# A change to a kernel

A Trainium2 kernel in raw Bass. Each change is traced through the code before it is run; then its result is given, and at the end why.

## The inputs

From the reference program:

~~~python
kernel_name = 'mk_xattn_seq_d1_seqx_r2_1ab7d9'
_drawn_inputs = setup_inputs
def setup_inputs(seed: int=0):
    np.random.seed(seed)
    _w = jnp.asarray
    def _rec_inputs():
        import jax
        import jax.numpy as jnp
        _rk = jax.random.key(seed)
        x = -0.000125 + 0.9999 * jax.random.normal(jax.random.fold_in(_rk, 1), (4, 1024, 1024), jnp.float32)
        _lenS = 1024 - jax.random.randint(jax.random.fold_in(_rk, 7), (4,), 0, max(1, 1024 // 4) + 1, jnp.int32)
        _lenS2 = 2048 - jax.random.randint(jax.random.fold_in(_rk, 8), (4,), 0, max(1, 2048 // 4) + 1, jnp.int32)
        _ctx_1024P = jax.random.normal(jax.random.fold_in(_rk, 11), (4, 16, 512), jnp.float32)
        _ctx_1024c = jax.random.dirichlet(jax.random.fold_in(_rk, 511), 0.3 * jnp.ones((16,), jnp.float32), (4, 2048))
        _ctx_1024t = jnp.einsum('bsk,bkd->bsd', _ctx_1024c, _ctx_1024P)
        _ctx_1024t = _ctx_1024t * jax.lax.rsqrt(jnp.mean(jnp.square(_ctx_1024t)) + 1e-12) * 0.953939
        ctx_1024 = 4.13588e-05 + 0.999923 * (_ctx_1024t + 0.3 * jax.random.normal(jax.random.fold_in(_rk, 611), (4, 2048, 512), jnp.float32))
        return (x, ctx_1024)
    x, ctx_1024 = _rec_inputs()
    def _L0_xattn_setup():
        import jax, jax.numpy as jnp
        import numpy as np
        EPS = 1e-06
        def _rmsnorm(x, w):
            var = jnp.mean(jnp.square(x), axis=-1, keepdims=True)
            return x * jax.lax.rsqrt(var + EPS) * w
        key = jax.random.key(seed)
        ks = jax.random.split(key, 6)
        B, N, M = (4, 2048, 1024)
        d_model, memory_dim = (1024, 512)
        hidden_states = jax.random.normal(ks[0], (B, N, d_model), dtype=jnp.float32)
        memory = jax.random.normal(ks[1], (B, M, memory_dim), dtype=jnp.float32)
        W_mem = jax.random.normal(ks[2], (d_model, memory_dim), dtype=jnp.float32) / np.sqrt(memory_dim)
        W_gate = jax.random.normal(ks[3], (d_model, 2 * d_model), dtype=jnp.float32) / np.sqrt(2 * d_model)
        b_gate = jax.random.normal(ks[4], (d_model,), dtype=jnp.float32) * 0.01
        norm_w = jnp.ones((d_model,), dtype=jnp.float32)
        return {'hidden_states': hidden_states, 'memory': memory, 'W_mem': W_mem, 'W_gate': W_gate, 'b_gate': b_gate, 'norm_w': norm_w}
    _L0_xattn_all = _L0_xattn_setup()
    _L0_xattn_in = {k: v for k, v in _L0_xattn_all.items() if k in ('W_mem', 'W_gate', 'b_gate', 'norm_w')}
    del _L0_xattn_all
    return {'x': x, 'ctx_1024': ctx_1024, 'L0_xattn_W_mem': _L0_xattn_in['W_mem'], 'L0_xattn_W_gate': _L0_xattn_in['W_gate'], 'L0_xattn_b_gate': _L0_xattn_in['b_gate'], 'L0_xattn_norm_w': _L0_xattn_in['norm_w']}
def setup_inputs(seed=0):
    import zlib
    import numpy as np
    out = dict(_drawn_inputs(seed))
    spreads = {'L0_xattn_norm_w': (1.0, 0.2)}
    factors = {'L0_xattn_b_gate': 50.71}
    for name, (base, spread) in spreads.items():
        noise = np.random.default_rng([zlib.crc32(name.encode()), seed]).standard_normal(out[name].shape)
        drawn = base * np.exp(spread * noise) if base else spread * noise
        out[name] = jnp.asarray(drawn.astype(out[name].dtype))
    for name, factor in factors.items():
        out[name] = (out[name] * factor).astype(out[name].dtype)
    return out
~~~

## The kernel

This version passes the check below. Parts that the changes do not touch are left out, as marked.

~~~python
from contextlib import ExitStack
import concourse.bass as bass
from concourse import mybir
ALU = mybir.AluOpType
ACT = mybir.ActivationFunctionType
AX_X = mybir.AxisListType.X
F32 = mybir.dt.float32
F32R = mybir.dt.float32r
P = 128
NQ = 4
SQ = 32
BANK = 512
# ... lines 13 to 15 left out
def build(nc, x, mem, w_mem, w_gate, b_gate, norm_w, out):
# ... lines 17 to 41 left out
    with ExitStack() as ctx:
# ... lines 43 to 50 left out
        F = sb("region_f", [P, 48 * KW], F32)
# ... lines 52 to 221 left out
        zt_t, z_sum, z_hi, z_ready = sem("zt_t"), sem("z_sum"), sem("z_hi"), sem("z_ready")
# ... lines 223 to 225 left out
        mt_t, mt_sum, mt_hi, mt_ready = sem("mt_t"), sem("mt_sum"), sem("mt_hi"), sem("mt_ready")
# ... lines 227 to 229 left out
        uq_sum, uq_hi, uq_ready = sem("uq_sum"), sem("uq_hi"), sem("uq_ready")
# ... lines 231 to 300 left out
        def _(sp):
# ... lines 302 to 489 left out
            for b in range(NB):
# ... lines 491 to 541 left out
                for i in range(1, UPB):
# ... lines 543 to 548 left out
                    if i == 3:
                        if b < NB - 1:
                            sp.wait_ge(mt_t, 4 * (H + 3))
# ... lines 552 to 555 left out
                    if i == UPB - 2:
# ... lines 557 to 563 left out
                        if b < NB - 1:
                            sp.wait_ge(mt_t, 4 * (H + 3) + 2)
# ... lines 566 to 568 left out
            sp.wait_ge(mt_t, 4 * (w_turn(HC) + 1))
            sp.wait_ge(ca_t, 2)
            load_am(1)
            sp.dma_start(c_nw, norm_w.rearrange("(a d) -> a d", a=1).to_broadcast([P, D])).then_inc(nw_loaded, 16)
            store_am(NB - 1, UPB - 1)
            sp.wait_ge(ca_ready, NGROUP)
            load_zx(1, 1)
            def load_xres(p):
                sp.dma_start(c_xres.rearrange("p (u d) -> p u d", u=2),
                             x_rows[bass.ds(p * (2 * P), 2 * P), :].rearrange("(u p) d -> p u d", u=2)
                             ).then_inc(xres_loaded, 16)
            load_xres(0)
            sp.wait_ge(am_stored, 64 * NUNIT)
            def pair_out(p, par, ahead=True, am_ahead=True):
                sp.wait_ge(fused_done, p * 2)
                load_xres(p)
                if ahead:
                    sp.wait_ge(gc_ev, p * NGEV)
                    load_zx(p + 1, 1 - par)
                if am_ahead:
                    sp.wait_ge(ca_t, p * 2 + 4)
                    load_am(p + 2)
                for u in range(2):
                    store_out(p - 1, 1 - par, u)
            sp.wait_ge(ca_t, 4)
            load_am(2)
            pair_out(1, 1)
            with sp.Fori(1, NPAIR // 2 - 1) as i:
                for par in range(2):
                    pair_out(i * 2 + par, par)
            pair_out(NPAIR - 2, 0, am_ahead=False)
            pair_out(NPAIR - 1, 1, ahead=False, am_ahead=False)
            store_out(NPAIR - 1, 1, 0)
            for n, h in enumerate((1, 0)):
                sp.wait_ge(out_ready, NUNIT + n)
                sp.dma_start(out_rows[ROWS - P:ROWS, BANK * h:BANK * (h + 1)], quad(c_u[1], 1, h)
                             ).then_inc(out_stored[1][1], 16)
            for u in range(2):
                sp.wait_ge(out_stored[0][u], 16 * (NPAIR // 2))
                sp.wait_ge(out_stored[1][u], 16 * (NPAIR // 2 + u))
        @block.gpsimd
        def _(pool):
            nc.gpsimd.memset(m_half[:], -0.5).then_inc(const_ready, 1)
            nc.gpsimd.memset(norm_eps[:], RMS_EPS).then_inc(const_ready, 1)
            pool.wait_ge(const_ready, 2)
            def w_sums(H, *ids):
                b11, b21, b12, b22, t1, t2, t3, t4 = w_blocks(H)
                for n in ids:
                    if n == 1:
                        if H == HG:
                            pool.wait_ge(wc_loaded, 16 * 4)
                        else:
                            pool.wait_ge(mt_t, 4 * (w_turn(H) + 1))
                        a, b, dst = b12, b11, t1
                    elif n == 2:
                        pool.wait_ge(mt_sum, 4 * H + 1)
                        a, b, dst = b22, t1, t2
                    elif n == 3:
                        a, b, dst = b22, b12, t3
                    else:
                        pool.wait_ge(mt_sum, 4 * H + 3)
                        pool.wait_ge(mt_ready, NPROD * H + 1)
                        a, b, dst = b21, t2, t4
                    nc.gpsimd.tensor_tensor(dst, a, b, ALU.subtract).then_inc(mt_sum, 1)
            def q_sums(L):
                raw, sums = q_area(L)
                a11, a12, a21, a22 = (raw[:, CB * k:CB * (k + 1)] for k in range(4))
                s1, s3, s2, s4 = (sums[:, CB * k:CB * (k + 1)] for k in range(4))
                pool.wait_ge(uq_loaded[L % 2], 16 * (L // 2 + 1))
                if L == 1:
                    pool.wait_ge(z_ev, NPAIR * NEV)
                nc.gpsimd.tensor_tensor(s1, a21, a22, ALU.add).then_inc(uq_sum, 1)
                nc.gpsimd.tensor_tensor(s3, a11, a21, ALU.subtract).then_inc(uq_sum, 1)
                pool.wait_ge(uq_sum, 4 * L + 1)
                nc.gpsimd.tensor_tensor(s2, s1, a11, ALU.subtract).then_inc(uq_sum, 1)
                pool.wait_ge(uq_sum, 4 * L + 3)
                nc.gpsimd.tensor_tensor(s4, a12, s2, ALU.subtract).then_inc(uq_sum, 1)
            def q_lo(L, *ids):
                for n in ids:
                    pool.wait_ge(uq_hi, 3 * L + n)
# ... lines 649 to 655 stand in the diff
            for b in range(NB):
                H, L = 2 * b, LPB * b
                if b == 0:
                    q_sums(1)
                    q_lo(1, 1, 2, 3)
                    q_sums(2)
                    q_lo(2, 1, 2, 3)
                    q_sums(3)
                    q_lo(3, 1, 2, 3)
                else:
                    q_lo(L, 3)
                    q_lo(L + 1, 1, 2, 3)
                    q_sums(L + 2)
                    q_lo(L + 2, 1, 2, 3)
                    q_sums(L + 3)
                    q_lo(L + 3, 1, 2, 3)
                    w_sums(H + 1, 4)
                for l in (4, 5):
                    q_sums(L + l)
                    q_lo(L + l, 1, 2, 3)
                w_sums(H + 2, 1, 2, 3, 4)
                if b < NB - 1:
                    q_sums(L + 6)
                    q_lo(L + 6, 1, 2)
                    q_sums(L + 7)
                else:
                    w_sums(H + 3, 4)
            def inverse_root(p, u):
                pool.wait_ge(sq_done, p * 2 + (u + 1))
                nc.gpsimd.tensor_tensor(mean_sq[:, u:u + 1], sq_mean[:, u:u + 1], norm_eps[:], ALU.add
                                        ).then_inc(var_done, 1)
                pool.wait_ge(var_done, p * 2 + (u + 1))
                nc.gpsimd.tensor_tensor(rstd[:, u:u + 1], mean_sq[:, u:u + 1], m_half[:], ALU.pow
                                        ).then_inc(rstd_done, 1)
            def pair_pool(p, par):
                for u in range(2):
                    inverse_root(p, u)
            with pool.Fori(0, NPAIR // 2 - 1) as i:
                for par in range(2):
                    pair_pool(i * 2 + par, par)
            pair_pool(NPAIR - 2, 0)
            def last_root(u, first, second):
                a, b = (sum_part[:, 2 * u + h:2 * u + h + 1] for h in (u, 1 - u))
                pool.wait_ge(sq_done, NUNIT - 2 + first)
                nc.gpsimd.tensor_tensor(mean_sq[:, u:u + 1], a, norm_eps[:], ALU.add).then_inc(var_done, 1)
                pool.wait_ge(sq_done, NUNIT - 2 + second)
                pool.wait_ge(var_done, NUNIT - 2 + 2 * u + 1)
                nc.gpsimd.tensor_tensor(mean_sq[:, u:u + 1], mean_sq[:, u:u + 1], b, ALU.add).then_inc(var_done, 1)
                pool.wait_ge(var_done, NUNIT - 2 + 2 * u + 2)
                nc.gpsimd.tensor_tensor(rstd[:, u:u + 1], mean_sq[:, u:u + 1], m_half[:], ALU.pow
                                        ).then_inc(rstd_done, 1)
            last_root(0, 1, 3)
            last_root(1, 2, 4)
        @block.scalar
        def _(act):
            def split_w(t):
                for n in range(2):
                    src, hi, _ = w_piece(t, n)
                    nc.scalar.copy(hi, src).then_inc(w_hi, 1)
            def split_tile(k, t):
                act.wait_ge(g_tile_t[k], t + 1)
                nc.scalar.copy((a_xt, a_xt1)[k][:, HI, t, :], g_slot(k, t)).then_inc(g_tile_hi[k], 1)
            def split_half(half):
                n = DT // 2 * BANK
                nc.scalar.copy(a_xt[:, HI, DT // 2 * half:DT // 2 * (half + 1), :].rearrange("p t n -> p (t n)"),
                               a_tf[:, n * half:n * (half + 1)]).then_inc(xt_hi, 1)
            def evacuate(k, c):
                if c == 0 and k > 1:
                    act.wait_ge(block_stored, 16 * k)
                act.wait_ge(q_done, k * CT + c + 1)
                if k < GB:
                    nc.scalar.copy(a_wc[k][:, c], bank[CT * k + c][:]).then_inc(q_ready, 1)
                else:
                    nc.scalar.copy(a_q[:, :, c, :], bank[c][:].rearrange("p (u n) -> p u n", u=TPB)
                                   ).then_inc(q_ready, 1)
            def w7_split(i, src):
                nc.scalar.copy(z_w[i][:, HI], quarter(src)).then_inc(w7_hi, 1)
            for h, (lo, hi) in enumerate(LEAD):
                for t in range(lo, hi):
                    split_tile(0, t)
# ... lines 736 to 801 left out
            def w_hi_of(H, *ids):
                for n in ids:
                    if n in (2, 3, 5, 7):
                        act.wait_ge(mt_sum, 4 * H + {2: 1, 3: 2, 5: 3, 7: 4}[n])
                    elif H == HG:
                        act.wait_ge(wc_loaded, 16 * 4)
                    else:
                        act.wait_ge(mt_t, 4 * w_turn(H) + {1: 1, 4: 2, 6: 4}[n])
                    if H == 0:
                        act.wait_ge(z_prod, LAST_PAIR + (1, 1, 2, 2, 4, 6, 6)[n - 1])
                    elif H == 1:
                        act.wait_ge(z_prod, LAST_PAIR + NPROD)
                    elif H % 2 == 0:
                        act.wait_ge(s_prod[n], GPB * (H // 2))
                    else:
                        act.wait_ge(av_done, (UPB * (H // 2) - 1) * MB + (n - 1) // 2 + 1)
                    nc.scalar.copy(c_w[w_region(H)][n - 1][:, HI].rearrange("p t n -> p (t n)"), w_product(H, n)
                                   ).then_inc(mt_hi, 1)
            def q_hi(L, *ids):
                b, l = divmod(L, LPB)
                for n in ids:
                    if n == 1:
                        act.wait_ge(uq_loaded[L % 2], 16 * (L // 2 + 1))
                    elif n == 2:
                        act.wait_ge(uq_sum, 4 * (L + 1))
                    last_use = s_prod[(4, 5, 7)[n - 1]]
                    if b == 0 and l < 2:
                        act.wait_ge(z_prod, LAST_PAIR + ((2, 4, 4), (5, 5, 5))[l][n - 1])
                    elif l == 0:
                        if n < 3:
                            act.wait_ge(last_use, GPB * b)
                        else:
                            act.wait_ge(av_done, UPB * b * MB)
                    elif l == 1:
                        act.wait_ge(av_done, UPB * b * MB - (3, 1, 0)[n - 1])
                    elif l == 2 and n == 2 and b > 0:
                        act.wait_ge(av_done, UPB * b * MB)
                    else:
                        act.wait_ge(last_use, GPB * b + (0, 0, 1, 2, 5, 6)[l])
                    nc.scalar.copy(left_group(L, n)[:, HI], q_group(L, n)).then_inc(uq_hi, 1)
# ... lines 842 to 847 left out
            def seed_b(b, h, k):
                act.wait_ge(s_prod[1], gemm(b, h, k) + 1)
                _, _, s_cb, _ = s_bank[k % 2]
                if b == 0 and h == 0 and k == 0:
                    act.wait_ge(z_ev, (NPAIR - 1) * NEV + EV_C21)
                if b > 0 and h == 0 and k == 0:
                    act.wait_ge(pt_ready, UPB * b * MB)
                nc.scalar.copy(s_cb, s_bank[k % 2][0]).then_inc(copy_b, 1)
            def keep_22(b, h, k):
                G = gemm(b, h, k)
                act.wait_ge(s_prod[2], G + 1)
                if G >= 2:
                    act.wait_ge(p_stored[k % 2][1], 16 * (G // 2))
                if G == 0:
                    act.wait_ge(uq_ready, 3)
                if b > 0 and h == 0 and k == 0:
                    act.wait_ge(pt_t, UPB * b * MB)
                if b > 0 and h == 0 and k == 1:
                    act.wait_ge(mt_t, 4 * (2 * b + 2))
                nc.scalar.copy(quad(s_out[k % 2], 1, 1), s_bank[k % 2][3]).then_inc(copy_22, 1)
            def keep_12(b, h, k):
                G = gemm(b, h, k)
                act.wait_ge(s_prod[3], G + 1)
                if G >= 2:
                    act.wait_ge(p_stored[k % 2][0], 16 * (G // 2))
                nc.scalar.copy(quad(s_out[k % 2], 0, 1), s_bank[k % 2][0]).then_inc(copy_12, 1)
            def exps(b, h, k, u):
                act.wait_ge(neg_ready[u], gemm(b, h, k) + 1)
                unit = 2 * pair_of(b, h, k) + u
                nc.scalar.activation(unit_tile(s_out[k % 2], u), bank_pair[2 * (k % 2) + 1 - u][:], ACT.Exp,
                                     bias=neg_max[:, UPB * h + unit:UPB * h + unit + 1], scale=SCALE,
                                     accum_out=half_sum[:, UPB * h + unit:UPB * h + unit + 1]).then_inc(exp_done[u], 1)
                if h:
                    nc.scalar.activation(weight[:, unit:unit + 1], neg_max[:, unit:unit + 1], ACT.Exp,
                                         bias=neg_max[:, UPB + unit:UPB + unit + 1], scale=-1.0).then_inc(wt_exp, 1)
            def scores_act(b, h, k, fill):
                seed_b(b, h, k)
                if h and k == 0:
                    mn_hi_of(b, 0)
                keep_22(b, h, k)
                fill(0)
                keep_12(b, h, k)
                if k:
                    exps(b, h, k - 1, 1)
                elif h:
                    exps(b, 0, PPB - 1, 1)
                fill(1)
                exps(b, h, k, 0)
            def pt_hi_of(b, i, g):
                A = UPB * b + i
                act.wait_ge(pt_t, A * MB + g + 1)
                if i > 0:
                    act.wait_ge(av_done, (A - 1) * MB + g + 1)
                elif g < MB - 1:
                    act.wait_ge(s_prod[5], GPB * (b + 1) - 1)
                else:
                    act.wait_ge(s_prod[7], GPB * (b + 1))
                nc.scalar.copy(b_pt(HI, g), ps_t[g % 2]).then_inc(pt_hi, 1)
            def first_half(b, i):
                A = UPB * b + i
                act.wait_ge(av_done, A * MB + 2)
                act.wait_ge(wt_step, NWT * (PPB * b + i // 2 + 1))
                if A > 0:
                    act.wait_ge(am_stored, 64 * A)
                col = am_unit(0, i)
                nc.scalar.activation(am_out[:], am_bank[i % 2][0], ACT.Copy, scale=weight[:, col:col + 1]
                                     ).then_inc(first_part, 1)
            def products_act(b, i, early=lambda: None, late=lambda: None, following=True):
                if i == 0:
                    pt_hi_of(b, 0, 2)
                pt_hi_of(b, i, 3)
                if i == 0:
                    pt_hi_of(b, 1, 0)
                if i == 0:
                    exps(b, 1, PPB - 1, 1)
                early()
                if following and i > 0:
                    pt_hi_of(b, i + 1, 0)
                if following:
                    pt_hi_of(b, i + 1, 1)
# ... lines 928 to 935 stand in the diff
                def fill(n):
                    if b == 0:
                        if k == 0:
                            q_hi(L + 1, *((1,), (2, 3))[n])
                        if k in (1, 2):
                            q_hi(L + k + 1, *((1, 2), (3,))[n] if k == 2 else ((1,), (2, 3))[n])
                        if k > 0:
                            w_hi_of(H + 1, *(((), (1,)), ((), (2,)), ((3, 4), (5, 6, 7)))[k - 1][n])
                        return
                    if k == 0 and n == 0:
                        q_hi(L, 3)
                    if k < 3:
                        q_hi(L + k + 1, *((1, 2), (3,))[n])
                        if n == 1:
                            w_hi_of(H + 1, 2 * k + 1, 2 * k + 2)
                    elif n == 1:
                        w_hi_of(H + 1, 7)
                return fill
            def fill_second(b, k):
                L = LPB * b
                def fill(n):
                    if k in (1, 2):
                        q_hi(L + 3 + k, *((1, 2), (3,))[n])
                        if n == 1:
                            mn_hi_of(b, k + 1)
                    elif k == 0:
                        if n == 1:
                            mn_hi_of(b, 1)
                    else:
                        pt_hi_of(b, 0, n)
                return fill
            def split_at(par, n, p):
                nc.scalar.copy((at_12, at_s, at_22)[n - 1][par][:, HI], atf_group(p, n)).then_inc(ca_hi, 1)
            def fill_early(b, i):
                H = 2 * b
                def early():
                    if i in (2, 3):
                        w_hi_of(H + 2, 2 * i - 3, 2 * i - 2)
                    if i == 4:
                        w_hi_of(H + 2, 5, 6, 7)
                return early
            def fill_late(b, i):
                def late():
                    if i == UPB - 2 and b < NB - 1:
                        q_hi(LPB * (b + 1), 1, 2)
                return late
            for b in range(NB):
                for k in range(PPB):
                    scores_act(b, 0, k, fill_first(b, k))
                for k in range(PPB):
                    scores_act(b, 1, k, fill_second(b, k))
                for i in range(UPB - 1):
                    products_act(b, i, fill_early(b, i), fill_late(b, i))
                if b < NB - 1:
                    products_act(b, UPB - 1, following=False)
            pt_hi_of(NB - 1, UPB - 1, 3)
            act.wait_ge(ca_t, 2)
            split_at(0, 1, 0)
            act.wait_ge(ca_sum, 4)
            split_at(0, 2, 0)
            w_hi_of(HC, 1, 2)
            first_half(NB - 1, UPB - 1)
            w_hi_of(HC, 3, 4)
            def seed_z(p):
                act.wait_ge(gz_prod, p * NPROD + 1)
                nc.scalar.copy(zb[:], za[:]).then_inc(gz_seed, 1)
            def gate(p, par, u, h, ev):
                act.wait_ge(gz_ev, p * NGEV + ev)
                v = quad(c_gate[par], u, h)
                nc.scalar.activation(v, v, ACT.Sigmoid).then_inc(gate_done, 1)
            def copy_c(p, product, dst, ps):
                act.wait_ge(gc_prod, p * NPROD + product)
                nc.scalar.copy(dst, ps[:]).then_inc(gc_copy, 1)
            def square(p, par, u, wait=True):
                act.wait_ge(fused_done, p * 2 + (u + 1))
                if u or wait:
                    act.wait_ge(sq_done, p * 2 + u)
                nc.scalar.activation(c_square, unit_tile(c_u[par], u), ACT.Square, scale=float(D) ** -0.5,
                                     accum_out=sq_mean[:, u:u + 1]
                                     ).then_inc(sq_done, 1)
# ... lines 1016 to 1042 left out
            w_hi_of(HC, 5, 6, 7)
# ... lines 1044 to 1068 left out
        def _(dve):
# ... lines 1070 to 1278 left out
            def w_transpose(H, j, halves=(0, 1)):
# ... lines 1280 to 1282 left out
                for kh in halves:
# ... lines 1284 to 1289 left out
                    if H == 1 and j == 1:
                        dve.wait_ge(mt_t, 4 * t + 2)
                    if H % 2 == 0 and H > 0:
                        dve.wait_ge(mn_ready, MB * (H // 2))
                    nc.vector.transpose(w_blocks(H)[2 * j + kh].rearrange("p (t b i) -> p t b i", t=CH, i=SQ),
                                        src[:, CH * kh:CH * (kh + 1)]).then_inc(mt_t, 1)
            def w_sums(H, *ids):
                b11, b21, b12, b22, t1, t2, t3, t4 = w_blocks(H)
                for n in ids:
                    if n == 1:
                        dve.wait_ge(mt_t, 4 * (w_turn(H) + 1))
                        a, b, dst = b12, b11, t1
                    elif n == 2:
                        dve.wait_ge(mt_sum, 4 * H + 1)
                        a, b, dst = b22, t1, t2
                    elif n == 3:
                        dve.wait_ge(mt_sum, 4 * H + 2)
                        a, b, dst = b22, b12, t3
                    else:
                        dve.wait_ge(mt_ready, NPROD * H + 1)
                        a, b, dst = b21, t2, t4
                    nc.vector.tensor_tensor(dst, a, b, ALU.subtract).then_inc(mt_sum, 1)
# ... lines 1312 to 1453 left out
            c_ain_units = [c_ain[:, C * u:C * (u + 1)] for u in range(2)]
            def gate_part(p, par, product, ps, u, h, opened=0):
                dve.wait_ge(gz_prod, p * NPROD + product)
                if opened:
                    dve.wait_ge(gz_ev, p * NGEV + opened)
                v = quad(c_gate[par], u, h)
                nc.vector.tensor_tensor(v, ps[:], v, ALU.add).then_inc(gz_ev, 1)
            def context_part(p, par, product, copied, ps, u, h):
                dve.wait_ge(gc_prod, p * NPROD + product)
                dve.wait_ge(gc_copy, p * 3 + copied)
                v = quad(c_u[par], u, h)
                nc.vector.tensor_tensor(v, ps[:], v, ALU.add).then_inc(gc_ev, 1)
            def gated(p, par, u, h, src, product=0, opened=0):
                if product:
                    dve.wait_ge(gc_prod, p * NPROD + product)
                if opened:
                    dve.wait_ge(gc_ev, p * NGEV + opened)
                dve.wait_ge(gate_done, p * 4 + GATE[u, h])
                nc.vector.tensor_tensor(quad(c_u[par], u, h), src, quad(c_gate[par], u, h), ALU.mult
                                        ).then_inc(gc_ev, 1)
            def scale(p, par, u):
                dve.wait_ge(rstd_done, p * 2 + (u + 1))
                v = unit_tile(c_u[par], u)
                nc.vector.scalar_tensor_tensor(out=v, in0=v, scalar=rstd[:, u:u + 1], in1=c_nw, op0=ALU.mult,
                                               op1=ALU.mult).then_inc(out_ready, 1)
            def residual_unit(p, par, u):
                dve.wait_ge(xres_loaded, p * 16 + 16)
                dve.wait_ge(gc_ev, p * NGEV + (U12, U21)[u])
                v = unit_tile(c_u[par], u)
                nc.vector.tensor_tensor(v, v, unit_tile(c_xres, u), ALU.add).then_inc(fused_done, 1)
            def pair_c(p, par, i=None, following=True):
                gated(p - 1, 1 - par, 1, 0, ca[:], product=7)
                residual_unit(p - 1, 1 - par, 1)
                dve.wait_ge(zx_loaded[par], (1 if i is None else i + 1) * 16)
                gate_part(p, par, 2, zf, 1, 1)
                gate_part(p, par, 3, za, 0, 1)
                if following:
                    transpose_am(p + 1, c_ain_units)
                gate_part(p, par, 4, zb, 0, 0)
                if following:
                    sums_of_am(p + 1)
                gate_part(p, par, 5, za, 1, 1, Z22_OPEN)
                if following:
                    split_at(p + 1, 1, 1 - par)
                scale(p - 1, 1 - par, 0)
                gate_part(p, par, 6, zf, 0, 1, Z12_OPEN)
                if following:
                    split_at(p + 1, 2, 1 - par)
                else:
                    scale(p - 1, 1 - par, 1)
                if i is not None:
                    dve.wait_ge(out_stored[par][0], i * 16)
                gated(p, par, 0, 0, cb[:], product=4)
                if not following:
                    residual(0, 0, U11)
                gate_part(p, par, 7, za, 1, 0)
                if following:
                    split_at(p + 1, 3, 1 - par)
                    scale(p - 1, 1 - par, 1)
                context_part(p, par, 5, COPY_22, ca, 1, 1)
                if following:
                    context_part(p, par, 6, COPY_12, cf, 0, 1)
                gated(p, par, 1, 1, quad(c_u[par], 1, 1), opened=U22_OPEN)
                if not following:
                    residual(1, 1, U22 - 1)
                    context_part(p, par, 6, COPY_12, cf, 0, 1)
                gated(p, par, 0, 1, quad(c_u[par], 0, 1), opened=U12_OPEN if following else U12_OPEN + 1)
                if following:
                    residual_unit(p, par, 0)
            LP = NPAIR - 1
            def residual(u, h, count):
                v = quad(c_u[1], u, h)
                dve.wait_ge(xres_loaded, NPAIR * 16)
                dve.wait_ge(gc_ev, LP * NGEV + count)
                nc.vector.tensor_tensor(v, v, quad(c_xres, u, h), ALU.add).then_inc(fused_done, 1)
            def block_first(i):
                if i == 2:
                    w_transpose(0, 0, (0,))
                if i == 6:
                    w_transpose(0, 0, (1,))
# ... lines 1534 to 1539 stand in the diff
                    w_lo(0, 2)
                if i == 3:
                    w_lo(0, 3, 4)
                if i == 4:
                    w_sums(0, 3, 4)
                if i == 6:
                    w_lo(0, 5, 6, 7)
            pair_dve(NPAIR - 2, after=False, between=block_first)
            pair_dve(NPAIR - 1, following=False, after=False, between=memory_first)
            def fill_first(b, k):
                H = 2 * b
                def fill(n):
                    if b == 0:
                        if k == 1 and n < 2:
                            w_transpose(1, n)
                        if k == 2 and n == 0:
                            w_sums(1, 1)
                            w_lo(1, 1)
                        if k == 2 and n == 1:
                            w_sums(1, 2, 3)
                        if k == 3 and n == 0:
                            w_sums(1, 4)
                            w_lo(1, 2)
                        if k == 3 and n == 1:
                            w_lo(1, 3, 4)
                    elif k > 0 and n < 2:
                        w_lo(H + 1, 2 * k - 1 + n)
                return fill
            def fill_second(b, k):
                H = 2 * b
                def fill(n):
                    if k == 0 and n == 0:
                        w_lo(H + 1, *((5, 6) if b == 0 else (7,)))
                    if b == 0 and k == 0 and n == 1:
                        w_lo(1, 7)
                    if k == 0 and n == 1:
                        mn_lo(b, 0, 0, 1)
                    if k in (1, 2) and n < 2:
                        mn_lo(b, k, n)
                    if k == 3 and n == 0:
                        pt_transpose(b, 0, 0)
                        pt_transpose(b, 0, 1)
                    if k == 3 and n == 1:
                        pt_lo_of(b, 0, 0)
                return fill
            def fill_early(b, i):
                H = 2 * b
                def early():
                    if b < NB - 1 and i == 0:
                        w_transpose(H + 2, 0)
                    if i == 5:
                        w_lo(H + 2, 7)
                    if i == 7:
                        w_transpose(H + 3, 1)
                        w_sums(H + 3, 1, 2, 3)
                return early
            def fill_late(b, i):
                H = 2 * b
                def late():
                    if b < NB - 1 and i == 1:
                        w_transpose(H + 2, 1)
                    if i in (2, 3, 4):
                        w_lo(H + 2, 2 * i - 3, 2 * i - 2)
                    if i == 5:
                        w_transpose(H + 3, 0)
                    if i == 6 and b == NB - 1:
                        w_transpose(HC, 1)
                return late
            for b in range(NB):
                for k in range(PPB):
                    scores_dve(b, 0, k, fill_first(b, k))
                for k in range(PPB):
                    scores_dve(b, 1, k, fill_second(b, k))
                add_last(b, 1, PPB - 1)
                pt_lo_of(b, 0, 1)
                pt_transpose(b, 0, 2)
                for i in range(UPB - 1):
                    products_dve(b, i, fill_early(b, i), fill_late(b, i))
                if b < NB - 1:
                    products_dve(b, UPB - 1, fill_early(b, UPB - 1), following=False)
# ... lines 1620 to 1625 left out
            w_sums(HC, 1, 2)
# ... lines 1627 to 1629 left out
            w_sums(HC, 3)
# ... lines 1631 to 1909 left out
~~~

## The check

Each version is built for the chip and then run in the instruction-level simulator with its race detector on. The run must end, and the outputs must be finite and agree with the reference within bounds. A version can fail by a data race, a semaphore race, a deadlock, NaN or inf, wrong values, a read of memory that it has not written, or a refusal by the build. The simulator fills memory that was never written with NaN and refuses most reads of bytes that still belong to an earlier tile.

## Change 1, to the kernel above

~~~diff
--- before.py
+++ after.py
@@ -649,7 +649,7 @@
                     v = left_group(L, n)
                     nc.gpsimd.tensor_tensor(v[:, LO], q_group(L, n), v[:, HI].bitcast(F32), ALU.subtract
                                             ).then_inc(uq_ready, 1)
-            w_sums(0, 1, 2)
+            pool.wait_ge(mt_t, 4)
             q_sums(0)
             q_lo(0, 1, 2)
             q_lo(0, 3)
@@ -928,8 +928,10 @@
                     pt_hi_of(b, i + 1, 2)
                 first_half(b, i)
                 late()
-            w_hi_of(0, 1, 2, 3, 4)
-            q_hi(0, 1, 2, 3)
+            w_hi_of(0, 1)
+            q_hi(0, 1, 2)
+            w_hi_of(0, 2, 3, 4)
+            q_hi(0, 3)
             w_hi_of(0, 5, 6, 7)
             def fill_first(b, k):
                 H, L = 2 * b, LPB * b
@@ -1534,6 +1536,7 @@
             def memory_first(i):
                 if i == 0:
                     w_transpose(0, 1)
+                    w_sums(0, 1, 2)
                 if i == 1:
                     w_lo(0, 1)
                 if i == 2:
~~~

### Trace

1. Diff, by hunk.
 - Pool: `w_sums(0, 1, 2)`, which wrote `t1` and `t2` of `w_blocks(0)` and raised `mt_sum` twice, becomes `pool.wait_ge(mt_t, 4)`.
 - Scalar: `q_hi(0, 1, 2)` moves between `w_hi_of(0, 1)` and `w_hi_of(0, 2, 3, 4)`, with `q_hi(0, 3)` after; this touches `mt_hi`, `uq_hi`, `c_w` and `left_group`.
 - Vector: `memory_first(0)` gains `w_sums(0, 1, 2)` after `w_transpose(0, 1)`.

2. Does the literal 4 replace the removed wait? Pool had `pool.wait_ge(mt_t, 4 * (w_turn(H) + 1))`. SP waits `4 * (H + 3)` for turn H+2, which agrees with `w_turn(0) = 0`, so the old threshold was also 4. The other removed wait, `mt_sum >= 1`, concerned Pool's own subtraction. `q_sums(0)` therefore keeps the foreign ordering it had, and it still waits `uq_loaded[0] >= 16`.

3. Are there four transposes before the Vector sum? `block_first` calls half 0 at i=2 and half 1 at i=6, giving `mt_t` 1 and 2. `w_transpose(0, 1)` in `memory_first(0)` runs both halves, giving 3 and 4. The Vector `w_sums` then executes `dve.wait_ge(mt_t, 4)`, which its own earlier instructions meet. The Trainium skill says that Vector's drain does not make a same-engine read-after-write safe; this semaphore wait does.

4. Sum dependencies: n=1 writes `t1 = b12 - b11` and raises `mt_sum` to 1. For n=2, `dve.wait_ge(mt_sum, 4 * H + 1)` is a wait for 1 before reading `t1`; the count becomes 2. At i=4, n=3 waits for 2, then n=4 waits `mt_ready >= 1`; the counts become 3 and 4. Scalar's thresholds 1, 2, 3 and 4 for products 2, 3, 5 and 7 still name the same values.

5. Can another increment meet those waits? For H=0 every increment is now Vector's. H=1 follows on Vector and ends at 8. Pool's first increment is H=2, after `mt_t >= 12`, whose transposes Vector issues after the H=1 sums. `pool.wait_ge(mt_sum, 9)` needs Pool's own ninth increment. No ambiguous count appears.

6. Could the write of `t1`/`t2` meet an older reader? Pool formerly wrote them on nothing beyond its constants and `mt_t >= 4`. Vector has that same wait plus its own history. The later Pool write for H=2 waits on transposes that follow `w_lo(0, 2)` on Vector. Both operands and output are SBUF fp32 subtraction operands, the form that `w_sums(0, 3, 4)` already uses on Vector.

7. Scalar counters: products of H=0 are still copied in order 1 to 7, so `mt_hi` retains its numbering. `q_hi` remains 1, 2, 3, so Pool's `uq_hi` waits of 1, 2 and 3 refer to the same groups. The location guards travel inside the functions: q groups wait for `z_prod` LAST_PAIR + 2, 4 and 4; weight products 2, 3 and 4 wait for +1, +2 and +2.

8. Can the earlier `q_hi(0, 2)` close a cycle? It waits `uq_sum >= 4`, hence Pool's `q_sums(0)`, hence `mt_t >= 4` from `memory_first(0)`. Pool needs no uq_hi before these sums, so this chain is acyclic. `w_lo(0, 1)` at i=1 needs only `w_hi_of(0, 1)`, still issued first.

9. The remaining chain is longer: `w_lo(0, 2)` at i=2 needs `w_hi_of(0, 2)`, now behind `q_hi(0, 2)` and therefore behind `z_prod` LAST_PAIR + 4. Does product 4 of the last z pair need a Vector step after i=2? The PE order, `pair_dve` body and w-piece loads are left out, so the bank recycling cannot be read directly. With `following=False`, this pair prepares no further pair. The printed gate analogue copies product 1 into `zb` on Scalar and reads product 4 from `zb`, so it suggests no late Vector evacuation before product 4, though that is not proof for this phase.

10. Does the source load of q group 0 hide another cycle? Its SP lines are left out; no printed line makes it wait for `mt_hi` 2 to 4. `q_lo(0, 1, 2)` then receives both hi pieces before `w_hi_of(0, 2)`, and `q_lo(0, 3)` receives the last one after it, with no printed wait back from that delay.

11. Counts and memory ordering agree. The riskiest new dependency is Vector's `w_lo(0, 2)` standing behind `z_prod` + 4; a hang there is the main residual possibility. The new `t1` access itself is closed by `dve.wait_ge(mt_t, 4 * (w_turn(H) + 1))`. The forecast is a pass.

Verdict before the run: it passes the check (chance of passing: 74 in 100).

### Result

The version passed the check.

## Why change 1 passed

A near version failed with a data race:

~~~text
RaceCondition: Single-core race (core 0)
READ(region_f) without proper synchronization with prior op WRITE(region_f) which is Pool instruction #8, but this READ is only synchronized with Pool instructions through #4.
Prior Instruction I-1415 :  PL TensorTensor wait:S[uq_loaded0]>=16 out=[dt.float32@region_f_set+1024:[[12288, 128], [1, 256]]] in=[dt.float32@prob_set+1536:[[2048, 128], [1, 256]], dt.float32@prob_set+1792:[[2048, 128], [1, 256]]] op=AluOpType.add  update:S[uq_sum]++1
[cut]
~~~

From that version to this one:

~~~diff
--- before.py
+++ after.py
@@ -650,4 +650,5 @@
                     nc.gpsimd.tensor_tensor(v[:, LO], q_group(L, n), v[:, HI].bitcast(F32), ALU.subtract
                                             ).then_inc(uq_ready, 1)
+            pool.wait_ge(mt_t, 4)
             q_sums(0)
             q_lo(0, 1, 2)
~~~

The easiest break was the wait that left Pool together with `w_sums(0, 1, 2)`. That call waited on `pool.wait_ge(mt_t, 4 * (w_turn(H) + 1))`, and `q_sums(0)` ran behind it. Inside `q_sums`, only `L == 1` waits for `z_ev`; `L == 0` waits for its load and its own earlier sums alone, which does not show that older readers of its sum area are finished. The added `pool.wait_ge(mt_t, 4)` restores an order: Vector raises `mt_t` to 4 at the end of `w_transpose(0, 1)` in `memory_first(0)`.

The near version differs by that one line. Its message names I-1415, an add into `region_f` that waits only `uq_loaded0` at 16 and raises `uq_sum`. That fits `s1` of `q_sums(0)`, since a count of 16 on slot 0, its first load, belongs to L = 0. A read of `region_f` was synchronised with Pool only through instruction #4, not #8. The reader is cut from the message; it is likely an earlier user of those bytes, because the printed readers of the sums wait on `uq_sum` or stand behind a step that does. The rule, from the message and code: a load semaphore orders the loaded input, not reuse of an output area whose older compute users the engine issuing the load was not ordered behind.

The moved sums are ordered by Vector's own `mt_t` and `mt_sum` waits.

On a chip. No chip run of this version is shown, and a pass in the simulator leaves that open.

The trace in hindsight. The forecast was right. Step 2 decided it: the literal 4 keeps the old threshold before `q_sums(0)`. It did not name the `region_f` reuse that this wait protects, and step 11 put the main risk elsewhere, in a hang.

Step 6 is false in "on nothing beyond its constants and `mt_t >= 4`": the write of `t2` also waited `mt_sum` at 1, as step 2 had noted.

Step 2's `w_turn(0) = 0` is inferred, since `w_turn` is left out. Step 8 on `w_lo(0, 1)` rests on an unprinted body, step 9 on an analogy with the gate phase, step 10 on unprinted SP lines. The pass settles the hang doubt of steps 9 and 10 in the simulator. The other counts recompute.

To carry over. When work moves from one engine to another, check which later writes on the old engine were ordered only by the waits inside the moved call, and whether an equal wait stays there.
